# Scatter side of the expert phase on the GpSimd queue: row-number buffers, loop unrolling and waits around the accumulating DMAs

A Trainium2 kernel in raw Bass, reviewed for correctness before it was run.

## The reference

~~~python
import numpy as np
import jax
import jax.numpy as jnp
def _softmax(x, axis=-1):
    return jax.nn.softmax(x, axis=axis)
def _gelu(x):
    return jax.nn.gelu(x, approximate=True)
def _silu(x):
    return jax.nn.silu(x)
def _sigmoid(x):
    return jax.nn.sigmoid(x)
def _layernorm(x, axis=-1, eps=1e-05):
    m = jnp.mean(x, axis=axis, keepdims=True)
    v = jnp.var(x, axis=axis, keepdims=True)
    return (x - m) / jnp.sqrt(v + eps)
def _scatter_add(tgt, idx, src, axis=0):
    return tgt.at[idx].add(src)
def _segment_sum(src, seg, n):
    return jax.ops.segment_sum(src, seg, n)
kernel_name = 'mk_seq_preln_d1_jaxref_r4_a7e169'
def setup_inputs(seed: int=0):
    np.random.seed(seed)
    _w = jnp.asarray
    def _L0_attn_setup():
        import jax, jax.numpy as jnp
        import numpy as np
        B, N, E, H = (1, 1024, 512, 16)
        D = E // H
        DEGREE = 4
        LN_EPS = 1e-05
        ROPE_BASE = 10000.0
        def rope_cos_sin(n, d):
            inv_freq = 1.0 / ROPE_BASE ** (jnp.arange(0, d, 2, dtype=jnp.float32) / d)
            t = jnp.arange(n, dtype=jnp.float32)[:, None] * inv_freq[None, :]
            return (jnp.cos(t), jnp.sin(t))
        def apply_rope(x, cos, sin):
            x1, x2 = jnp.split(x, 2, axis=-1)
            c = cos[None, :, None, :]
            s = sin[None, :, None, :]
            return jnp.concatenate([x1 * c - x2 * s, x1 * s + x2 * c], axis=-1)
        def layernorm(x, scale, bias, eps=LN_EPS):
            m = jnp.mean(x, axis=-1, keepdims=True)
            v = jnp.var(x, axis=-1, keepdims=True)
            return (x - m) * jax.lax.rsqrt(v + eps) * scale + bias
        def polynomial_attention(q, k, v, degree, is_causal):
            a = jnp.einsum('bhnd,bhmd->bhnm', q, k) ** degree
            if is_causal:
                a = jnp.tril(a)
            denom = jnp.sum(a, axis=-1, keepdims=True)
            return jnp.einsum('bhnm,bhmd->bhnd', a / denom, v)
        key = jax.random.key(seed)
        k0, k1, k2 = jax.random.split(key, 3)
        x = jax.random.normal(k0, (B, N, E), dtype=jnp.float32)
        w_qkv = jax.random.normal(k1, (E, 3 * E), dtype=jnp.float32) * (1.0 / np.sqrt(E))
        w_out = jax.random.normal(k2, (E, E), dtype=jnp.float32) * (1.0 / np.sqrt(E))
        ln_scale = jnp.ones((D,), dtype=jnp.float32)
        ln_bias = jnp.zeros((D,), dtype=jnp.float32)
        return {'x': x, 'w_qkv': w_qkv, 'w_out': w_out, 'ln_scale': ln_scale, 'ln_bias': ln_bias}
    _L0_attn_in = _L0_attn_setup()
    def _L0_ffn_setup():
        import jax, jax.numpy as jnp
        import numpy as np
        NUM_EXPERTS = 16
        TOP_K = 4
        N_GROUP = 4
        TOPK_GROUP = 2
        SCALING = 2.5
        def _route(x, gate_weight, expert_bias):
            logits = x @ gate_weight.T
            scores = jax.nn.sigmoid(logits)
            biased = scores + expert_bias[None, :]
            T = x.shape[0]
            gsz = NUM_EXPERTS // N_GROUP
            grp = biased.reshape(T, N_GROUP, gsz)
            top2, _ = jax.lax.top_k(grp, 2)
            group_scores = top2.sum(-1)
            _, gidx = jax.lax.top_k(group_scores, TOPK_GROUP)
            gmask = jax.nn.one_hot(gidx, N_GROUP, dtype=scores.dtype).sum(1)
            emask = jnp.repeat(gmask, gsz, axis=1)
            masked = jnp.where(emask > 0, biased, -jnp.inf)
            _, sel = jax.lax.top_k(masked, TOP_K)
            w = jnp.take_along_axis(scores, sel, axis=1)
            w = w / (w.sum(-1, keepdims=True) + 1e-20)
            return (w * SCALING, sel)
        def _moe(x, w, sel, gate_proj, up_proj, down_proj):
            cw = (jax.nn.one_hot(sel, NUM_EXPERTS, dtype=x.dtype) * w[..., None]).sum(1)
            def body(acc, inp):
                g, u, d, we = inp
                y = jax.nn.silu(x @ g.T) * (x @ u.T) @ d.T
                return (acc + we[:, None] * y, None)
            out, _ = jax.lax.scan(body, jnp.zeros_like(x), (gate_proj, up_proj, down_proj, cw.T))
            return out
        key = jax.random.key(seed)
        ks = jax.random.split(key, 9)
        B, S, H, I = (2, 256, 512, 256)
        w = lambda k, shape: jax.random.normal(k, shape, jnp.float32) * 0.02
        return {'hidden_states': jax.random.normal(ks[0], (B, S, H), jnp.float32), 'gate_weight': w(ks[1], (NUM_EXPERTS, H)), 'expert_bias': jnp.zeros((NUM_EXPERTS,), jnp.float32), 'gate_proj': w(ks[2], (NUM_EXPERTS, I, H)), 'up_proj': w(ks[3], (NUM_EXPERTS, I, H)), 'down_proj': w(ks[4], (NUM_EXPERTS, H, I)), 'shared_gate': w(ks[5], (I, H)), 'shared_up': w(ks[6], (I, H)), 'shared_down': w(ks[7], (H, I))}
    _L0_ffn_in = _L0_ffn_setup()
    _d = {'L0_attn_x': _L0_attn_in['x'], 'L0_attn_w_qkv': _L0_attn_in['w_qkv'], 'L0_attn_w_out': _L0_attn_in['w_out'], 'L0_attn_ln_scale': _L0_attn_in['ln_scale'], 'L0_attn_ln_bias': _L0_attn_in['ln_bias'], 'L0_ffn_gate_weight': _L0_ffn_in['gate_weight'], 'L0_ffn_expert_bias': _L0_ffn_in['expert_bias'], 'L0_ffn_gate_proj': _L0_ffn_in['gate_proj'], 'L0_ffn_up_proj': _L0_ffn_in['up_proj'], 'L0_ffn_down_proj': _L0_ffn_in['down_proj'], 'L0_ffn_shared_gate': _L0_ffn_in['shared_gate'], 'L0_ffn_shared_up': _L0_ffn_in['shared_up'], 'L0_ffn_shared_down': _L0_ffn_in['shared_down']}
    _x0 = _d['L0_attn_x']
    _d['L0_attn_x'] = jax.random.normal(jax.random.fold_in(jax.random.key(seed), 1), (4, 512, 512), dtype=_x0.dtype)
    del _x0
    return _d
def reference(L0_attn_x, L0_attn_w_qkv, L0_attn_w_out, L0_attn_ln_scale, L0_attn_ln_bias, L0_ffn_gate_weight, L0_ffn_expert_bias, L0_ffn_gate_proj, L0_ffn_up_proj, L0_ffn_down_proj, L0_ffn_shared_gate, L0_ffn_shared_up, L0_ffn_shared_down):
    def _L0_attn_ref(x, w_qkv, w_out, ln_scale, ln_bias):
        import jax, jax.numpy as jnp
        import numpy as np
        B, N, E, H = (1, 1024, 512, 16)
        D = E // H
        DEGREE = 4
        LN_EPS = 1e-05
        ROPE_BASE = 10000.0
        def rope_cos_sin(n, d):
            inv_freq = 1.0 / ROPE_BASE ** (jnp.arange(0, d, 2, dtype=jnp.float32) / d)
            t = jnp.arange(n, dtype=jnp.float32)[:, None] * inv_freq[None, :]
            return (jnp.cos(t), jnp.sin(t))
        def apply_rope(x, cos, sin):
            x1, x2 = jnp.split(x, 2, axis=-1)
            c = cos[None, :, None, :]
            s = sin[None, :, None, :]
            return jnp.concatenate([x1 * c - x2 * s, x1 * s + x2 * c], axis=-1)
        def layernorm(x, scale, bias, eps=LN_EPS):
            m = jnp.mean(x, axis=-1, keepdims=True)
            v = jnp.var(x, axis=-1, keepdims=True)
            return (x - m) * jax.lax.rsqrt(v + eps) * scale + bias
        def polynomial_attention(q, k, v, degree, is_causal):
            a = jnp.einsum('bhnd,bhmd->bhnm', q, k) ** degree
            if is_causal:
                a = jnp.tril(a)
            denom = jnp.sum(a, axis=-1, keepdims=True)
            return jnp.einsum('bhnm,bhmd->bhnd', a / denom, v)
        b, n, e = x.shape
        proj = x @ w_qkv
        q, k, v = jnp.split(proj, 3, axis=-1)
        q = q.reshape(b, n, H, D)
        k = k.reshape(b, n, H, D)
        v = v.reshape(b, n, H, D)
        cos, sin = rope_cos_sin(n, D)
        q = apply_rope(q, cos, sin)
        k = apply_rope(k, cos, sin)
        q = q.transpose(0, 2, 1, 3)
        k = k.transpose(0, 2, 1, 3)
        v = v.transpose(0, 2, 1, 3)
        q = layernorm(q, ln_scale, ln_bias)
        k = layernorm(k, ln_scale, ln_bias)
        out = polynomial_attention(q, k, v, DEGREE, True)
        out = out.transpose(0, 2, 1, 3).reshape(b, n, e)
        out = out @ w_out
        return out
    def _L0_ffn_ref(hidden_states, gate_weight, expert_bias, gate_proj, up_proj, down_proj, shared_gate, shared_up, shared_down):
        import jax, jax.numpy as jnp
        import numpy as np
        NUM_EXPERTS = 16
        TOP_K = 4
        N_GROUP = 4
        TOPK_GROUP = 2
        SCALING = 2.5
        def _route(x, gate_weight, expert_bias):
            logits = x @ gate_weight.T
            scores = jax.nn.sigmoid(logits)
            biased = scores + expert_bias[None, :]
            T = x.shape[0]
            gsz = NUM_EXPERTS // N_GROUP
            grp = biased.reshape(T, N_GROUP, gsz)
            top2, _ = jax.lax.top_k(grp, 2)
            group_scores = top2.sum(-1)
            _, gidx = jax.lax.top_k(group_scores, TOPK_GROUP)
            gmask = jax.nn.one_hot(gidx, N_GROUP, dtype=scores.dtype).sum(1)
            emask = jnp.repeat(gmask, gsz, axis=1)
            masked = jnp.where(emask > 0, biased, -jnp.inf)
            _, sel = jax.lax.top_k(masked, TOP_K)
            w = jnp.take_along_axis(scores, sel, axis=1)
            w = w / (w.sum(-1, keepdims=True) + 1e-20)
            return (w * SCALING, sel)
        def _moe(x, w, sel, gate_proj, up_proj, down_proj):
            cw = (jax.nn.one_hot(sel, NUM_EXPERTS, dtype=x.dtype) * w[..., None]).sum(1)
            def body(acc, inp):
                g, u, d, we = inp
                y = jax.nn.silu(x @ g.T) * (x @ u.T) @ d.T
                return (acc + we[:, None] * y, None)
            out, _ = jax.lax.scan(body, jnp.zeros_like(x), (gate_proj, up_proj, down_proj, cw.T))
            return out
        B, S, H = hidden_states.shape
        x = hidden_states.reshape(-1, H)
        w, sel = _route(x, gate_weight, expert_bias)
        out = _moe(x, w, sel, gate_proj, up_proj, down_proj)
        shared = jax.nn.silu(x @ shared_gate.T) * (x @ shared_up.T) @ shared_down.T
        return (out + shared).reshape(B, S, H)
    x = L0_attn_x
    x = x + _L0_attn_ref(_layernorm(x, axis=-1), L0_attn_w_qkv, L0_attn_w_out, L0_attn_ln_scale, L0_attn_ln_bias)
    x = x + _L0_ffn_ref(_layernorm(x, axis=-1), L0_ffn_gate_weight, L0_ffn_expert_bias, L0_ffn_gate_proj, L0_ffn_up_proj, L0_ffn_down_proj, L0_ffn_shared_gate, L0_ffn_shared_up, L0_ffn_shared_down)
    return x
_drawn_inputs = setup_inputs
def setup_inputs(seed=0):
    import zlib
    import numpy as np
    out = dict(_drawn_inputs(seed))
    spreads = {'L0_attn_ln_scale': (1.0, 0.2),
     'L0_attn_ln_bias': (0.0, 0.1),
     'L0_ffn_expert_bias': (0.0, 0.1)}
    factors = {}
    for name, (base, spread) in spreads.items():
        noise = np.random.default_rng([zlib.crc32(name.encode()), seed]).standard_normal(out[name].shape)
        drawn = base * np.exp(spread * noise) if base else spread * noise
        out[name] = jnp.asarray(drawn.astype(out[name].dtype))
    for name, factor in factors.items():
        out[name] = (out[name] * factor).astype(out[name].dtype)
    return out
~~~

## The kernel before

This version passed the check below.

Parts that the change does not touch are left out, as marked.

~~~python
from contextlib import ExitStack
import numpy as np
import concourse.bass as bass
from concourse import mybir
F32 = mybir.dt.float32
F16 = mybir.dt.float16
I32 = mybir.dt.int32
ALU = mybir.AluOpType
ACT = mybir.ActivationFunctionType
AX_X = mybir.AxisListType.X
P = 128
B, N, E = 4, 512, 512
H, D = 16, 32
HG = P // D
NG = H // HG
T = B * N
MB = N // P
EC = E // P
NX, TOPK, NGR, GTOP = 16, 4, 4, 2
GSZ = NX // NGR
FF = 256
FC = FF // P
ROUTE_SCALE = 2.5
EPS = 1e-5
TB = T // P
RT = T * TOPK // P + NX
NT = TB + RT
WC = 32
XW = E + WC
XS, WS = 1024.0, 256.0
QS = 64.0
HMAX = 4096.0
NC6 = EC + FC
HC = NC6 // 2
PIECE = HC * E // 2
JB = T // P
NCOL = NX * JB
CH = NCOL // P
NEG = 1.0e30
class Tile:
    def __init__(self, r, lo):
        self.r, self.lo, self.par = r, lo, lo % 2
    def at(self, d=0):
        return self.lo + d if self.r is None else self.r * 2 + (self.lo + d)
    def plus(self, d):
        return Tile(self.r, self.lo + d)
    def uses(self, d=0):
        return self.lo // 2 + 1 + d if self.r is None else self.r + (self.lo // 2 + 1 + d)
    def is_(self, n):
        return self.r is None and self.lo == n
    def below(self, n):
        return self.r is None and self.lo < n
    def shared(self):
        return self.lo < TB
def tile_pairs(eng, lo, hi, step):
    with eng.Fori(0, (hi - lo) // 2) as r:
        step(Tile(r, lo))
        step(Tile(r, lo + 1))
def constants():
    c = {}
    inv = (1.0 / np.float32(10000.0) ** (np.arange(0, D, 2, dtype=np.float32) / np.float32(D))).astype(np.float32)
    t = np.arange(N, dtype=np.float32)[:, None] * inv[None, :]
    cos, sin = np.cos(t).astype(np.float32), np.sin(t).astype(np.float32)
    lay = lambda a: a.reshape(MB, P, D).transpose(1, 0, 2)
    c["rope_cos"] = lay(np.concatenate([cos, cos], 1))
    c["rope_sin"] = lay(np.concatenate([-sin, sin], 1))
    c["ident"] = np.eye(P)
    c["ident16"] = np.eye(P)
    i = np.arange(P)
    c["causal"] = i[:, None] <= i[None, :]
    c["before"] = i[:, None] < i[None, :]
    e = np.arange(NX)
    c["tie16"] = np.tile((e[None, :] < e[:, None]).reshape(1, NX * NX), (P, 1))
    g = np.arange(NGR)
    c["tie4"] = np.tile((g[None, :] < g[:, None]).reshape(1, NGR * NGR), (P, 1))
    c["iota"] = np.tile(np.arange(NCOL)[None, :], (P, 1))
    col = np.arange(NCOL).reshape(CH, P).T
    c["col_piece"] = col % JB
    c["col_onehot"] = (col // JB)[:, :, None] == e[None, None, :]
    c["col_id"] = np.repeat((col // JB + 1)[:, :, None], P, 2)
    c["token"] = np.arange(1, T + 1).reshape(TB, P).T
    c["free_row"] = (T + 1 + np.arange(P))[:, None]
    return {k: np.ascontiguousarray(v.reshape(P, -1).astype(np.float32)) for k, v in c.items()}
def build(nc, x, w_qkv, w_out, ln_scale, ln_bias, gate_w, expert_bias, w_experts, cst, out):
    ctx = ExitStack()
    with ctx:
        sb = lambda n, s, d=F32: ctx.enter_context(nc.sbuf_tensor(n, s, d))
        sem = lambda n: ctx.enter_context(nc.semaphore(n))
        x1_dram = nc.dram_tensor("x1_scratch", [TB, P, E], F32, kind="Internal").ap()
        xn_dram = nc.dram_tensor("xn_scratch", [T + P, XW], I32, kind="Internal").ap()
        w16_dram = nc.dram_tensor("w16_scratch", [(NX + 1) * P, 2, NC6, E], F16, kind="Internal").ap()
        EW = EC * 2 * FF
        arena = sb("arena", [P, (NX + 1) * EW])
        EARLY = 5
        SPLIT = 3
        stage = arena[:, EARLY * EW:EARLY * EW + 2 * HC * E].rearrange("p (j n) -> p j n", j=2)
        halves = arena[:, EARLY * EW + 2 * HC * E:EARLY * EW + 4 * HC * E].bitcast(F16).rearrange(
            "p (j h n) -> p j h n", j=2, h=2)
        top = [(EARLY + SPLIT) * EW]
        def over(shape):
            n = int(np.prod(shape))
            a = arena[:, top[0]:top[0] + n]
            top[0] += n
            assert top[0] <= (NX + 1) * EW
            return a.rearrange("p (a b) -> p a b", a=shape[0]) if len(shape) == 2 else a
        gu = arena[:].bitcast(F16).rearrange("p (e h c n) -> p e h c n", e=NX + 1, h=2, c=EC)
        wqkv = over([EC, 3 * E])
# ... lines 108 to 112 left out
        C = {k: sb("c_" + k, [P, v.shape[1]]) for k, v in cst.items()}
# ... lines 114 to 122 left out
        seen = sb("seen", [P, MB + 1, NX])
        row_id = sb("row_id", [P, RT], I32)
        expert_id = sb("expert_id", [P, RT], I32)
        oh4 = sb("oh4", [P, MB * TOPK * NX])
        tmp4 = sb("tmp4", [P, MB])
        tile_hot = sb("tile_hot", [P, CH, RT])
        d16, d16i, d2 = sb("d16", [P, 2, NX]), sb("d16i", [P, 2, NX], I32), sb("d2", [P, 3, CH])
        free = sb("free", [P, RT])
        att = ExitStack()
        sa = lambda n, s, d=F32: att.enter_context(nc.sbuf_tensor(n, s, d))
        xin = sa("xin", [P, MB, E])
        vtok = sa("vtok", [P, MB, E])
        qkn = sa("qkn", [P, 2 * E])
        s_p4 = sa("s_p4", [P, 2, HG, N])
        t1, t2 = s_sq[:, 0:2, :].rearrange("p j n -> p (j n)"), s_sq[:, 2:4, :].rearrange("p j n -> p (j n)")
        xn2 = s_p4[:, 0]
        qk32 = s_p4[:, 1, 2:4, :]
        x2T = s_p4[:, 1, 0:2, :].rearrange("p j (c n) -> p j c n", c=EC)
        ra = sa("ra", [P, MB * TOPK, P], F16)
        rb = sa("rb", [P, MB * TOPK, NCOL], F16)
        cmp = rb[:].rearrange("p i n -> p (i n)").bitcast(F32)
        cmp1, cmp2 = cmp[:, 0:MB * NX * NX], cmp[:, MB * NX * NX:2 * MB * NX * NX]
        st = sa("st", [P, MB, 6])
        mv = sa("mv", [P, MB, 2])
        sd = sa("sd", [P, MB])
        logit = sa("logit", [P, MB * NX])
        first = sa("first", [P, 3, MB])
        hs = sa("hs", [P, 3, 2 * H])
        rec = qkn[:, 0:N]
        xn16 = vtok[:].rearrange("p m e -> p (m e)").bitcast(F16).rearrange("p (m h e) -> p m h e", m=MB, h=2)
        attT = xnT
        sc, bi, mb, rank, ws = (sa(n, [P, MB, NX]) for n in ("sc", "bi", "mb", "rank", "ws"))
        sel = sa("sel", [P, MB, NX])
        gp = sa("gp", [P, 8, MB * NGR * 2])
        ek = sa("ek", [P, MB, TOPK])
        ki = sa("ki", [P, 3, MB * TOPK], I32)
        kf = sa("kf", [P, 2, MB * TOPK])
        tok4 = sa("tok4", [P, MB])
        att.close()
        moe = ExitStack()
        sm = lambda n, s, d=F32: moe.enter_context(nc.sbuf_tensor(n, s, d))
        xg = sm("xg", [P, 2, XW], I32)
        hT = sm("hT", [P, 2, 2 * FC, P], F16)
        x1r = sm("x1r", [P, 2, E])
        wd = sm("wd", [P, 2, 2, FC, E], F16)
        xgT = sm("xgT", [P, 2, 2 * EC, P], F16)
        sg = sm("sg", [P, 2, FF])
        hh = sm("hh", [P, 2, FF])
        h16 = sm("h16", [P, 2, 2, FF], F16)
        hsc = sm("hsc", [P, 2, 4])
        yy = sm("yy", [P, 2, E])
        gidx = sm("gidx", [P, 2], I32)
        sidx = sm("sidx", [P, 2], I32)
        wr = sm("wr", [P, 2])
        moe.close()
        bank = [ctx.enter_context(nc.psum_tensor(f"bank{i}", [P, 512], F32)) for i in range(8)]
        quad = lambda bk: bk[:].rearrange("p (c n) -> p c n", c=4)
        oct16 = lambda bk: bk[:].bitcast(F16).rearrange("p (c n) -> p c n", c=8)
        consts_in, wqkv_in, wout_in, experts_in = map(sem, ("consts_in", "wqkv_in", "wout_in", "experts_in"))
        stage_in = [sem("stage_in0"), sem("stage_in1")]
        halves_out = [sem("halves_out0"), sem("halves_out1")]
        hi_done, lo_done, xhi_done, xn16_ready, up_used = map(sem, (
            "hi_done", "lo_done", "xhi_done", "xn16_ready", "up_used"))
        xin_in, xres_in, x1_out, xn2_out = map(sem, ("xin_in", "xres_in", "x1_out", "xn2_out"))
        memset_done = sem("memset_done")
        var1, std1, xn_ready = sem("var1"), sem("std1"), sem("xn_ready")
        xT_ps, xT_sb, qkv_ps = sem("xT_ps"), sem("xT_sb"), sem("qkv_ps")
        rope_parts, centred, squares, hvar, hstd, qkn_ready = map(sem, (
            "rope_parts", "centred", "squares", "hvar", "hstd", "qkn_ready"))
        v_sb, qkT_ps, qkT_sb = sem("v_sb"), sem("qkT_ps"), sem("qkT_sb")
        qk_lo, high_written, norm_known, logits_sb = map(sem, ("qk_lo", "high_written", "norm_known", "logits_sb"))
        p4_done = [sem("p4_done_even"), sem("p4_done_odd")]
        scores_ps, sq_done, p4_masked, pv_done, att_done = map(sem, (
            "scores_ps", "sq_done", "p4_masked", "pv_done", "att_done"))
        proj_ps, x1_ready, var2, std2, xn2_ready = map(sem, ("proj_ps", "x1_ready", "var2", "std2", "xn2_ready"))
        x2T_ps, x2T_sb, logits_ps, scores_sig, sel_ready, pos_ps, ab_ready, tab_ps = map(sem, (
            "x2T_ps", "x2T_sb", "logits_ps", "scores_sig", "sel_ready", "pos_ps", "ab_ready", "tab_ps"))
        count_ps, tiles_known, ids_ps, ids_ready = map(sem, (
            "count_ps", "tiles_known", "ids_ps", "ids_ready"))
        weights_ready, weights_out, zeros_out, weights_here = map(sem, (
            "weights_ready", "weights_out", "zeros_out", "weights_here"))
        numbers = sem("numbers")
        xg_in = [sem("xg_in0"), sem("xg_in1")]
        rows_in = [sem("rows_in0"), sem("rows_in1")]
        wd_in = [sem("wd_in0"), sem("wd_in1")]
        added = sem("added")
        gT_ps, gT_sb, gu_ps, silu_done, h_ready, hT_ps, hT_sb, y_ps, y_sb = map(sem, (
            "gT_ps", "gT_sb", "gu_ps", "silu_done", "h_ready", "hT_ps", "hT_sb", "y_ps", "y_sb"))
        x1r_in = [sem("x1r_in0"), sem("x1r_in1")]
        fin_out = [sem("fin_out0"), sem("fin_out1")]
        ident_in = sem("ident_in")
        NCST = len(cst) - 1 + 6
        block = ctx.enter_context(nc.Block())
        FIRST = 11
        def all_tiles(eng, step, routing):
            for t in range(FIRST):
                step(Tile(None, t))
                routing(t)
            tile_pairs(eng, FIRST, TB - 1, step)
            for t in range(TB - 1, TB + 3):
                step(Tile(None, t))
            tile_pairs(eng, TB + 3, NT - 1, step)
            step(Tile(None, NT - 1))
        @block.sync
        def _(sp):
# ... lines 228 to 233 left out
            for j in range(HG):
                if j < 2:
                    sp.dma_start(ln_s[64 * j:64 * j + 64, :], ln_scale[64 * j:64 * j + 64, :]).then_inc(consts_in, 16)
                else:
                    sp.dma_start(ln_b[64 * j - 128:64 * j - 64, :], ln_bias[64 * j - 128:64 * j - 64, :]).then_inc(consts_in, 16)
            sp.dma_start(gwT[:], gate_w).then_inc(consts_in, 16)
# ... lines 240 to 243 left out
            zeros = s_p4[:, 0, 0:2, :].rearrange("p j n -> p (j n)")
            sp.dma_start(xn_dram[T:T + P, :], zeros[:, 0:XW].bitcast(I32)).then_inc(weights_out, 16)
            sp.dma_start(out[T:T + P, :], zeros[:, 0:E]).then_inc(zeros_out, 16)
            def load_half(n):
# ... lines 248 to 256 left out
            def load_expert(e):
                sp.dma_start(gu[:, bass.ds(e, 1)].rearrange("p a h c n -> p (a h) (c n)"),
                             w16_dram[bass.ds(e * P, P), :, 0:EC, :].rearrange("p h c n -> p h (c n)")
                             ).then_inc(experts_in, 16)
            def store_weights(b):
                sp.wait_ge(weights_ready, b + 1)
                sp.dma_start(xn_dram[N * b:N * b + N, E:XW].rearrange("(m p) e -> p m e", p=P),
                             wrow[:].bitcast(I32)).then_inc(weights_out, 16)
            def load_rows(t):
                k = t.par
                if not t.below(2):
                    sp.wait_ge(gT_ps, t.at(-1))
                sp.dma_start(xg[:, k, 0:E], xn_dram[bass.ds(t.at() * P, P), 0:E]).then_inc(rows_in[k], 16)
            NH = 2 * (NX + 1)
            load_half(0)
            load_half(1)
            for b in range(B):
# ... lines 274 to 293 left out
                sp.dma_start(xn_dram[N * b:N * b + N, 0:E].rearrange("(m p) e -> p m e", p=P),
                             xn16.rearrange("p m h e -> p m (h e)").bitcast(I32)).then_inc(xn2_out, 16)
                if b + 1 < B:
                    sp.wait_ge(x1_out, 16 * (b + 1))
                    sp.dma_start(xres[:], x[b + 1]).then_inc(xres_in, 16)
            def load_residual(t):
                sp.dma_start(x1r[:, t.par], x1_dram[bass.ds(t.at(), 1)].rearrange("m p e -> p (m e)")
                             ).then_inc(x1r_in[t.par], 16)
            def store_result(t):
                sp.wait_ge(y_sb, t.at(1))
                sp.dma_start(out[bass.ds(t.at() * P, P), :], yy[:, t.par]).then_inc(fin_out[t.par], 16)
            def load_down(t):
                k = t.par
                if not t.below(2):
                    sp.wait_ge(y_ps, t.at(-1))
                e = 0 if t.shared() else sp.value_load(expert_id[0:1, bass.ds(t.at(-TB), 1)], min_val=0, max_val=NX)
                sp.dma_start(wd[:, k].rearrange("p h c n -> p h (c n)"),
                             w16_dram[bass.ds(e * P, P), :, EC:NC6, :].rearrange("p h c n -> p h (c n)")
                             ).then_inc(wd_in[k], 16)
            def shared_step(t):
                if t.r is not None or t.lo < TB - 2:
                    load_rows(t.plus(2))
                if not t.below(3):
                    store_result(t.plus(-3))
                    load_residual(t.plus(-1))
            def shared_and_expert(t):
                shared_step(t)
# ... lines 321 to 329 left out
            APART = NX - EARLY - SPLIT
            for t in (1, 2):
                shared_and_expert(Tile(None, t))
            tile_pairs(sp, 3, 1 + APART, shared_and_expert)
            for n in range(NH - 2, NH):
                store_half(n)
# ... lines 336 to 348 left out
            store_result(Tile(None, TB - 1))
            tile_pairs(sp, TB + 2, NT, load_down)
        @block.tensor
        def _(pe):
# ... lines 353 to 360 left out
            def qkv(b, m):
                pe.wait_ge(xT_sb, b * MB + (m + 1))
                for w in range(3):
                    if m:
                        pe.wait_ge(*((rope_parts, b * MB + m) if w < 2 else (v_sb, b * MB + m)))
                    for c in range(EC):
                        mm = pe.matmul(bank[w][:], xnT[:, c, m * P:m * P + P], wqkv[:, c, w * E:w * E + E],
# ... lines 368 to 398 left out
            def sequence(b, before):
                if before is not None:
                    pe.wait_ge(x1_ready, b * MB)
                pe.wait_ge(wqkv_in, 16)
                pe.wait_ge(consts_in, 16 * NCST)
                pe.wait_ge(memset_done, 1)
                for m in range(MB):
                    qkv(b, m)
                    if m:
                        qk_transposes(b, m - 1)
                    if before is not None and m == 2:
                        pe.wait_ge(xT_sb, b * MB + MB)
                        for k in range(2):
                            transposed_rows(before, xn2, xn2_ready, k, x2T_ps, x2T_sb)
                if before is not None:
                    logits(before, 0)
                    for m in range(2, MB):
# ... lines 416 to 421 left out
                for i in range(NG * MB + 1):
                    if i < NG * MB:
                        g, kb = divmod(i, MB)
                        order = [(n, j) for n in range(3) for j in range(HG)]
                        for n, j in order:
                            if i and n == 0:
                                pe.wait_ge(sq_done, b * (NG * MB * HG) + (HG * (i - 1) + j + 1))
                            if i == 0 and n == 0 and j == 3 and before is not None:
                                pe.wait_ge(logits_sb, b)
                            r, kh, qh = slice(D * j, D * j + D), n // 2, n % 2
# ... lines 432 to 477 left out
            def gather_T(t):
                k = t.par
                if t.shared():
                    pe.wait_ge(rows_in[k], t.uses() * 16)
                else:
                    pe.wait_ge(xg_in[k], t.plus(-TB).uses() * 16)
                if not t.below(2):
                    pe.wait_ge(gT_sb, t.at(-1))
# ... lines 486 to 488 left out
            def gate_up(t, e, chunks):
                k = t.par
                for c in chunks:
                    for xh, wh in ((0, 0), (0, 1), (1, 0)):
                        w = gu[:, 0, wh, c, :] if e is None else gu[:, bass.ds(e, 1), wh, c, :]
                        mm = pe.matmul(bank[2 + k][:], xgT[:, k, xh * EC + c, :], w,
                                       start=(c == 0 and xh + wh == 0), stop=(c == EC - 1 and xh == 1))
                return mm
            def hidden_T(t):
                k = t.par
                pe.wait_ge(h_ready, t.at(1))
                if not t.below(1):
# ... lines 501 to 504 left out
            def down(t):
                k = t.par
                pe.wait_ge(hT_sb, t.at(1))
                pe.wait_ge(wd_in[k], 16 if t.shared() else t.plus(-TB).uses(1) * 16)
                if not t.below(2):
                    pe.wait_ge(y_sb, t.at(-1))
                for c in range(FC):
                    for hh_, wh in ((0, 0), (0, 1), (1, 0)):
                        mm = pe.matmul(bank[5 + k][:], hT[:, k, hh_ * FC + c, :], wd[:, k, wh, c, :],
                                       start=(c == 0 and hh_ + wh == 0), stop=(c == FC - 1 and hh_ == 1))
                mm.then_inc(y_ps, 1)
            def step(t):
                if t.is_(TB):
                    pe.wait_ge(ids_ready, 1)
                    pe.wait_ge(experts_in, 16 * (NX + 1))
                e = None if t.shared() else pe.value_load(expert_id[0:1, bass.ds(t.at(-TB), 1)], min_val=0, max_val=NX)
                pe.wait_ge(gT_sb, t.at(1))
                if not t.below(2):
                    pe.wait_ge(h_ready, t.at(-1))
                gate_up(t, e, range(EC - 1))
                if not t.is_(0):
                    hidden_T(t.plus(-1))
                gate_up(t, e, range(EC - 1, EC)).then_inc(gu_ps, 1)
                if not t.is_(NT - 1):
                    gather_T(t.plus(1))
                if not t.is_(0):
                    down(t.plus(-1))
            def routing(t):
                if t == 3:
# ... lines 534 to 548 left out
            gather_T(Tile(None, 0))
            all_tiles(pe, step, routing)
            hidden_T(Tile(None, NT - 1))
            down(Tile(None, NT - 1))
        @block.scalar
        def _(act):
# ... lines 555 to 596 left out
            def sequence(b, before):
                for m in range(MB):
                    act.wait_ge(qkv_ps, b * (3 * MB) + (3 * m + 3))
                    if m == 0 and before is not None:
                        act.wait_ge(xn2_out, b * 16)
                    act.activation(vtok[:, m, :], bank[2][:], ACT.Copy).then_inc(v_sb, 1)
                    if m:
                        qkT(b, m - 1)
                    if before is not None and m == MB - 1:
                        copy_rows(before, 0)
                        copy_rows(before, 1)
# ... lines 608 to 610 left out
                    act.activation(hs[:, 1, :], hs[:, 0, :], ACT.Sqrt, bias=eps[:, 0:1], scale=1.0 / D).then_inc(hstd, 1)
                if before is not None:
                    copy_rows(before, 2)
                    copy_rows(before, 3)
                qkT(b, MB - 1)
                if before is not None:
                    copy_logits(before)
                def fourth(i, j):
# ... lines 619 to 623 left out
                for i in range(NG * MB):
# ... lines 625 to 633 left out
                    fourth(i, 3)
                    if i == 0 and before is not None:
                        gate_scores(before)
                    split_next(b, i)
# ... lines 638 to 655 left out
            sequence(0, None)
            with act.Fori(0, B - 1) as r:
                sequence(r + 1, r)
            for m in range(MB):
# ... lines 660 to 662 left out
            def copy_hidden(t):
                k = t.par
                act.wait_ge(hT_ps, t.at(1))
                if not t.below(2):
                    act.wait_ge(y_ps, t.at(-1))
                act.activation(hT[:, k], oct16(bank[4])[:, 0:2 * FC], ACT.Copy).then_inc(hT_sb, 1)
            def copy_T(t):
                k = t.par
                act.wait_ge(gT_ps, t.at(1))
                if not t.below(2):
                    act.wait_ge(gu_ps, t.at(-1))
                act.activation(xgT[:, k], oct16(bank[k]), ACT.Copy).then_inc(gT_sb, 1)
            def step(t):
                k = t.par
                if not t.is_(0):
                    copy_hidden(t.plus(-1))
                act.wait_ge(gu_ps, t.at(1))
                if not t.below(2):
                    act.wait_ge(up_used, t.at(-1))
                act.activation(sg[:, k], bank[2 + k][:, 0:FF], ACT.Silu, scale=1.0 / (XS * WS)).then_inc(silu_done, 1)
                if not t.is_(NT - 1):
                    copy_T(t.plus(1))
            act.wait_ge(xn16_ready, B)
            copy_T(Tile(None, 0))
            all_tiles(act, step, lambda t: split_next(B, t) if t < 4 else None)
            copy_hidden(Tile(None, NT - 1))
        @block.gpsimd
        def _(pool):
            pool.memset(eps[:], EPS)
            pool.memset(ones[:], 1.0)
            pool.memset(seen[:, 0, :], 0.0)
            pool.memset(slot_tab[:], 0.0)
            pool.memset(wrow[:], 0.0)
            pool.memset(s_p4[:, 0, 0:2, :], 0.0)
            pool.drain()
            pool.memset(tile_hot[:], 0.0).then_inc(memset_done, 1)
            pool.wait_ge(consts_in, 16 * NCST)
            def sequence(b):
                for i in range(NG * MB):
                    for j in range(HG):
                        pool.wait_ge(p4_done[j % 2], b * (NG * MB * 2) + (2 * i + j // 2 + 1))
                        d = s_p4[:, i % 2, j, 0:P]
                        pool.tensor_tensor(d, d, C["causal"][:], ALU.mult).then_inc(p4_masked, 1)
                    split_lo(b, i)
            def split_lo(b, i):
                j, q = i // 2 % 2, i % 2
                a = slice(q * PIECE, q * PIECE + PIECE)
                pool.wait_ge(hi_done, b * (NG * MB) + (i + 1))
                pool.tensor_tensor(halves[:, j, 1, a], stage[:, j, a], halves[:, j, 0, a], ALU.subtract
                                   ).then_inc(lo_done, 1)
            sequence(0)
            with pool.Fori(0, B - 1) as r:
                sequence(r + 1)
            for i in range(4):
                split_lo(B, i)
            def weight(t):
                k = t.par
                pool.wait_ge(gT_ps, t.at(1))
                pool.wait_ge(h_ready, t.at(-1))
                e = pool.value_load(expert_id[0:1, bass.ds(t.at(-TB), 1)], min_val=0, max_val=NX)
                pool.tensor_copy(wr[:, k:k + 1], xg[:, k, E:XW].bitcast(F32)[:, bass.ds(e, 1)]
                                 ).then_inc(weights_here, 1)
            def gather_numbers(t, again=False):
                if not t.below(TB + 2):
                    pool.wait_ge(xg_in[t.par], t.plus(-TB).uses(0 if again else -1) * 16)
                pool.tensor_copy(gidx[:, t.par:t.par + 1], row_id[:, bass.ds(t.at(-TB), 1)]).then_inc(numbers, 1)
            def scatter_numbers(t):
                pool.tensor_copy(sidx[:, t.par:t.par + 1], row_id[:, bass.ds(t.at(-TB), 1)]).then_inc(numbers, 1)
            def gather(t):
                k = t.par
                pool.indirect_dma_start(out=xg[:, k], out_offset=None, in_=xn_dram,
                                        in_offset=bass.IndirectOffsetOnAxis(ap=gidx[:, k:k + 1], axis=0)
                                        ).then_inc(xg_in[k], 16)
            def scatter(t):
                k = t.par
                pool.indirect_dma_start(out=out, out_offset=bass.IndirectOffsetOnAxis(ap=sidx[:, k:k + 1], axis=0),
                                        in_=yy[:, k], in_offset=None, compute_op=ALU.add).then_inc(added, 16)
            def weight_and_rows(t):
                weight(t.plus(-2))
                pool.wait_ge(weights_here, t.at(-1 - TB))
                pool.wait_ge(numbers, t.at(-1 - TB) * 2 if not t.below(TB + 4) else t.at(2 - TB))
                if t.is_(NT - 1):
                    gather_numbers(t.plus(-1), again=True)
                else:
                    gather_numbers(t.plus(1))
                gather(t)
            def step(t):
                weight_and_rows(t)
                pool.wait_ge(y_sb, t.at(-3))
                pool.wait_ge(added, t.at(-4 - TB) * 16)
                scatter_numbers(t.plus(-3))
                scatter(t.plus(-4))
            pool.wait_ge(ids_ready, 1)
            gather_numbers(Tile(None, TB))
            pool.wait_ge(xn2_out, 16 * B)
            pool.wait_ge(weights_out, 16 * (B + 1))
            pool.wait_ge(gT_ps, TB - 1)
            pool.wait_ge(numbers, 1)
            gather_numbers(Tile(None, TB + 1))
            gather(Tile(None, TB))
            pool.wait_ge(gT_ps, TB)
            pool.wait_ge(numbers, 2)
            scatter_numbers(Tile(None, TB))
            gather(Tile(None, TB + 1))
            gather_numbers(Tile(None, TB + 2))
            for t in range(TB + 2, TB + 4):
                weight_and_rows(Tile(None, t))
            for k in range(2):
                pool.wait_ge(fin_out[k], 16 * TB // 2)
            pool.wait_ge(zeros_out, 16)
            t = Tile(None, TB + 4)
            weight_and_rows(t)
            pool.wait_ge(y_sb, t.at(-3))
            scatter_numbers(t.plus(-3))
            scatter(t.plus(-4))
            step(Tile(None, TB + 5))
            tile_pairs(pool, TB + 6, NT - 2, step)
            step(Tile(None, NT - 2))
            step(Tile(None, NT - 1))
            for t in range(NT, NT + 4):
                t = Tile(None, t)
                if t.below(NT + 2):
                    weight(t.plus(-2))
                pool.wait_ge(y_sb, t.at(-3))
                pool.wait_ge(added, t.at(-4 - TB) * 16)
                pool.wait_ge(numbers, RT + t.at(-2 - TB))
                if t.below(NT + 3):
                    scatter_numbers(t.plus(-3))
                else:
                    gather_numbers(t.plus(-4), again=True)
                scatter(t.plus(-4))
            pool.wait_ge(added, 16 * RT)
        @block.vector
        def _(dve):
            heads = lambda a: a.rearrange("p (h d) -> p h d", d=D)
            per_head = lambda a: a.unsqueeze(2).to_broadcast([P, 2 * H, D])
            def norm_stats(m, src, last):
                dve.bn_stats(st[:, m, :], src[:, m, :])
                if last is not None:
                    dve.drain()
                    for k in range(MB):
                        i = dve.bn_aggr(mv[:, k, :], st[:, k, :])
                    i.then_inc(last, 1)
            def normed(dst, src, ready):
                dve.reciprocal(sd[:], sd[:])
                dve.drain()
                for m in range(MB):
                    dve.tensor_scalar(dst[:, m, :], src[:, m, :], mv[:, m, 0:1], sd[:, m:m + 1],
                                      ALU.subtract, ALU.mult).then_inc(ready, 1)
            fl = lambda a: a.rearrange("p m e -> p (m e)")
            n1, n2 = MB * NGR, MB * NGR * 2
            oh = oh4[:].rearrange("p (m k e) -> p m k e", m=MB, k=TOPK)
            row = lambda a: a.unsqueeze(2).to_broadcast([P, MB, TOPK, NX])
            member = lambda a: a.unsqueeze(2).to_broadcast([P, n1, GSZ])
            groups = lambda a: fl(a).rearrange("p (g s) -> p g s", s=GSZ)
            def compare(val, n):
                q = "p (m e f) -> p m e f"
                c1 = cmp1[:, 0:MB * n * n].rearrange(q, m=MB, e=n)
                c2 = cmp2[:, 0:MB * n * n].rearrange(q, m=MB, e=n)
                f = val.unsqueeze(2).to_broadcast([P, MB, n, n])
                e = val.unsqueeze(3).to_broadcast([P, MB, n, n])
                dve.tensor_tensor(c1, f, e, ALU.is_gt)
                dve.tensor_tensor(c2, f, e, ALU.is_equal)
                dve.drain()
            def ranks(dst, n, tie):
                q = "p (m e f) -> p m e f"
                c1 = cmp1[:, 0:MB * n * n].rearrange(q, m=MB, e=n)
                c2 = cmp2[:, 0:MB * n * n].rearrange(q, m=MB, e=n)
                dve.tensor_tensor(c2, c2, tie.rearrange("p (e f) -> p e f", e=n).unsqueeze(1).to_broadcast(
                    [P, MB, n, n]), ALU.mult)
                dve.drain()
                dve.tensor_tensor(c1, c1, c2, ALU.add)
                dve.drain()
                dve.tensor_reduce(dst, c1, AX_X, ALU.add)
                dve.drain()
            def group_sums(b):
                dve.tensor_copy(tok4[:], C["token"][:, bass.ds(b * MB, MB)])
                dve.wait_ge(scores_sig, b + 1)
                dve.tensor_tensor(bi[:], sc[:], ebias[:].unsqueeze(1).to_broadcast([P, MB, NX]), ALU.add)
# ... lines 842 to 928 left out
            def first_norm_stats(n):
                dve.wait_ge(xin_in, n * 16)
                for m in range(MB):
                    norm_stats(m, xin, var1 if m == MB - 1 else None)
            def first_norm(n):
                dve.wait_ge(std1, n)
# ... lines 935 to 948 left out
            def sequence(b, before):
                for m in range(MB):
# ... lines 951 to 953 left out
                    for w in range(2):
                        ps, a1, a2 = heads(bank[w][:]), heads(t1[:, w * E:w * E + E]), heads(t2[:, w * E:w * E + E])
                        dve.tensor_tensor(a1, ps, cos, ALU.mult)
                        for h in range(2):
                            lo, hi = h * D // 2, (1 - h) * D // 2
                            sin = C["rope_sin"][:, m * D + lo:m * D + lo + D // 2].unsqueeze(1).to_broadcast([P, H, D // 2])
                            i = dve.tensor_tensor(a2[:, :, lo:lo + D // 2], ps[:, :, hi:hi + D // 2], sin, ALU.mult)
                    i.then_inc(rope_parts, 1)
                    dve.drain()
# ... lines 963 to 980 left out
                for i in range(NG * MB):
# ... lines 982 to 988 left out
                    if i and kb == 0:
                        finish(b, i // MB - 1)
                    if before is not None:
                        if i == 1:
                            group_sums(before)
# ... lines 994 to 1011 left out
                finish(b, NG - 1)
                if before is not None:
                    add_table(before)
                dve.wait_ge(xres_in, b * 16 + 16)
# ... lines 1016 to 1019 left out
                for m in range(MB):
                    norm_stats(m, xres, var2 if m == MB - 1 else None)
                dve.wait_ge(std2, b + 1)
                normed(xn2, xres, xn2_ready)
# ... lines 1024 to 1037 left out
            sequence(0, None)
            with dve.Fori(0, B - 1) as r:
                sequence(r + 1, r)
            group_sums(B - 1)
# ... lines 1042 to 1076 left out
            def find_rows():
# ... lines 1078 to 1083 left out
                dve.drain()
                dve.tensor_copy(row_id[:], free[:]).then_inc(ids_ready, 1)
            def routing(t):
                b = B - 1
# ... lines 1088 to 1130 left out
            def output(t):
                k = t.par
                if t.shared():
# ... lines 1134 to 1137 left out
                    dve.scalar_tensor_tensor(out=yy[:, k], in0=bank[5 + k][:], scalar=hsc[:, k, 3:4], in1=x1r[:, k],
                                             op0=ALU.mult, op1=ALU.add).then_inc(y_sb, 1)
                    return
                if t.below(TB + 2):
                    dve.wait_ge(fin_out[k], 16 * TB // 2)
                else:
                    dve.wait_ge(added, t.at(-TB - 1) * 16)
                dve.wait_ge(y_ps, t.at(1))
                dve.tensor_scalar(yy[:, k], bank[5 + k][:], hsc[:, k, 3:4], None, ALU.mult).then_inc(y_sb, 1)
            def step(t):
                hidden(t)
                if not t.is_(0):
# ... lines 1150 to 1152 left out
def kernel(**inputs):
# ... lines 1154 to 1163 left out
    arrays = {
# ... lines 1165 to 1167 left out
        "ln_scale": put(np.tile(a["attn_ln_scale"], HG)[:, None]),
        "ln_bias": put(np.tile(a["attn_ln_bias"], HG)[:, None]),
        "gate_w": put(a["ffn_gate_weight"].T.reshape(EC, P, NX).transpose(1, 0, 2)),
        "expert_bias": put(np.tile(a["ffn_expert_bias"][None, :], (P, 1))),
# ... lines 1172 to 1175 left out
    dram = lambda n, v: nc.dram_tensor(n, v.shape, F32, kind="ExternalInput").ap()
    aps = {k: dram(k, v) for k, v in arrays.items()}
    cst = {k: dram("const_" + k, v) for k, v in consts.items()}
    out = nc.dram_tensor("out", (T + P, E), F32, kind="ExternalOutput").ap()
# ... lines 1180 to 1184 left out
~~~

## The change

The change lets GpSimd run further ahead in the expert phase. The row numbers of the scatters get four slots instead of two, so copying the next numbers no longer has to wait for the scatter just issued. The main GpSimd loop is unrolled by four so that each tile's slot is a build-time constant, and the wait on `added` is relaxed by one tile. At the start and in the tail, the number copies move ahead of the waits for the result rows.

~~~diff
--- before.py
+++ after.py
@@ -37,16 +37,17 @@
 NCOL = NX * JB
 CH = NCOL // P
 NEG = 1.0e30
 class Tile:
-    def __init__(self, r, lo):
-        self.r, self.lo, self.par = r, lo, lo % 2
+    def __init__(self, r, lo, step=2):
+        self.r, self.lo, self.step, self.par, self.quarter = r, lo, step, lo % 2, lo % 4
     def at(self, d=0):
-        return self.lo + d if self.r is None else self.r * 2 + (self.lo + d)
+        return self.lo + d if self.r is None else self.r * self.step + (self.lo + d)
     def plus(self, d):
-        return Tile(self.r, self.lo + d)
+        return Tile(self.r, self.lo + d, self.step)
     def uses(self, d=0):
-        return self.lo // 2 + 1 + d if self.r is None else self.r + (self.lo // 2 + 1 + d)
+        n = self.lo // 2 + 1 + d
+        return n if self.r is None else self.r + n if self.step == 2 else self.r * (self.step // 2) + n
     def is_(self, n):
         return self.r is None and self.lo == n
     def below(self, n):
         return self.r is None and self.lo < n
@@ -55,8 +56,12 @@
 def tile_pairs(eng, lo, hi, step):
     with eng.Fori(0, (hi - lo) // 2) as r:
         step(Tile(r, lo))
         step(Tile(r, lo + 1))
+def tile_fours(eng, lo, hi, step):
+    with eng.Fori(0, (hi - lo) // 4) as r:
+        for k in range(4):
+            step(Tile(r, lo + k, 4))
 def constants():
     c = {}
     inv = (1.0 / np.float32(10000.0) ** (np.arange(0, D, 2, dtype=np.float32) / np.float32(D))).astype(np.float32)
     t = np.arange(N, dtype=np.float32)[:, None] * inv[None, :]
@@ -171,10 +176,11 @@
         h16 = sm("h16", [P, 2, 2, FF], F16)
         hsc = sm("hsc", [P, 2, 4])
         yy = sm("yy", [P, 2, E])
         gidx = sm("gidx", [P, 2], I32)
-        sidx = sm("sidx", [P, 2], I32)
+        sidx = sm("sidx", [P, 4], I32)
         wr = sm("wr", [P, 2])
+        turn = sm("turn", [P, 1])
         moe.close()
         bank = [ctx.enter_context(nc.psum_tensor(f"bank{i}", [P, 512], F32)) for i in range(8)]
         quad = lambda bk: bk[:].rearrange("p (c n) -> p c n", c=4)
         oct16 = lambda bk: bk[:].bitcast(F16).rearrange("p (c n) -> p c n", c=8)
@@ -726,17 +732,17 @@
                 if not t.below(TB + 2):
                     pool.wait_ge(xg_in[t.par], t.plus(-TB).uses(0 if again else -1) * 16)
                 pool.tensor_copy(gidx[:, t.par:t.par + 1], row_id[:, bass.ds(t.at(-TB), 1)]).then_inc(numbers, 1)
             def scatter_numbers(t):
-                pool.tensor_copy(sidx[:, t.par:t.par + 1], row_id[:, bass.ds(t.at(-TB), 1)]).then_inc(numbers, 1)
+                pool.tensor_copy(sidx[:, t.quarter:t.quarter + 1], row_id[:, bass.ds(t.at(-TB), 1)]).then_inc(numbers, 1)
             def gather(t):
                 k = t.par
                 pool.indirect_dma_start(out=xg[:, k], out_offset=None, in_=xn_dram,
                                         in_offset=bass.IndirectOffsetOnAxis(ap=gidx[:, k:k + 1], axis=0)
                                         ).then_inc(xg_in[k], 16)
             def scatter(t):
-                k = t.par
-                pool.indirect_dma_start(out=out, out_offset=bass.IndirectOffsetOnAxis(ap=sidx[:, k:k + 1], axis=0),
+                k, q = t.par, t.quarter
+                pool.indirect_dma_start(out=out, out_offset=bass.IndirectOffsetOnAxis(ap=sidx[:, q:q + 1], axis=0),
                                         in_=yy[:, k], in_offset=None, compute_op=ALU.add).then_inc(added, 16)
             def weight_and_rows(t):
                 weight(t.plus(-2))
                 pool.wait_ge(weights_here, t.at(-1 - TB))
@@ -748,9 +754,9 @@
                 gather(t)
             def step(t):
                 weight_and_rows(t)
                 pool.wait_ge(y_sb, t.at(-3))
-                pool.wait_ge(added, t.at(-4 - TB) * 16)
+                pool.wait_ge(added, t.at(-5 - TB) * 16)
                 scatter_numbers(t.plus(-3))
                 scatter(t.plus(-4))
             pool.wait_ge(ids_ready, 1)
             gather_numbers(Tile(None, TB))
@@ -771,26 +777,26 @@
                 pool.wait_ge(fin_out[k], 16 * TB // 2)
             pool.wait_ge(zeros_out, 16)
             t = Tile(None, TB + 4)
             weight_and_rows(t)
+            scatter_numbers(t.plus(-3))
             pool.wait_ge(y_sb, t.at(-3))
-            scatter_numbers(t.plus(-3))
             scatter(t.plus(-4))
             step(Tile(None, TB + 5))
-            tile_pairs(pool, TB + 6, NT - 2, step)
+            tile_fours(pool, TB + 6, NT - 2, step)
             step(Tile(None, NT - 2))
             step(Tile(None, NT - 1))
             for t in range(NT, NT + 4):
                 t = Tile(None, t)
                 if t.below(NT + 2):
                     weight(t.plus(-2))
-                pool.wait_ge(y_sb, t.at(-3))
-                pool.wait_ge(added, t.at(-4 - TB) * 16)
                 pool.wait_ge(numbers, RT + t.at(-2 - TB))
                 if t.below(NT + 3):
                     scatter_numbers(t.plus(-3))
                 else:
                     gather_numbers(t.plus(-4), again=True)
+                pool.wait_ge(y_sb, t.at(-3))
+                pool.wait_ge(added, t.at(-4 - TB) * 16)
                 scatter(t.plus(-4))
             pool.wait_ge(added, 16 * RT)
         @block.vector
         def _(dve):
~~~

## The check

The check is the build for the chip, then a run in the instruction-level simulator with its race detector on. The run must end, and the outputs must be finite and agree with the reference within bounds. The ways it can end:

A. it passes
B. a data race: two accesses to the same memory (SBUF, PSUM or DRAM) that nothing orders, a PSUM bank conflict among them
C. a semaphore race: a wait that different increments can meet, or an increment or clear that is not ordered with a wait and can change what the wait sees
D. deadlock or hang: instructions wait on each other for ever, whether the build finds the cycle, the simulator stops, or the run times out
E. NaN or inf turns up in an output or on the way
F. wrong values: finite, but they differ from the reference by more than the check allows
G. a read of memory that was never written or still holds another tile's data, or an access out of bounds
H. the build refuses the kernel: no space, an operand or instruction that the hardware rules do not allow, or a check of the builder such as low-precision accumulation
I. the chip stops the program with an error

## The review, before the run

Sizes: T = 2048, TB = 16, RT = 80, NT = 96.

**Loop and tile arithmetic: safe.** `tile_fours(pool, TB + 6, NT - 2, step)` covers tiles 22 to 93, which is 72 tiles or 18 trips of four. `at()` gives 4r + lo, and `uses()` gives 2r + lo//2 + 1 + d. `plus` carries `step` along. Because 4r does not change lo % 4, `quarter` and `par` hold on every trip. Other engines keep step 2 and never read `quarter`.

**`numbers`: safe.**
- Before step(21) there are 8 increments, and the wait is (21-17)*2 = 8.
- Each step adds two, so every wait in the loop covers all earlier copies. That includes `scatter_numbers(t-4)`, made in step t-1 and used by `scatter(t-4)`.
- Before tile NT there are 81 gather copies and 77 scatter copies, 158 in all. The tail waits for RT + 78 = 158, then 159, 160 and 161.

**`sidx` reuse: covered if `added` means what it says.** `scatter_numbers(t-3)` overwrites the slot of `scatter(t-7)`. The wait `t.at(-5 - TB) * 16` counts the scatters through t-6. In the tail, slot 1 (tile 93) was last used by tile 89, which the wait of step 95 (74*16) includes. The early copy at TB+4 writes the unused slot 1.

**`yy` reuse.** `output(t)` waits for `added` at (t-TB-1)*16, the scatters through t-2. Two slots suffice under the same condition on `added`.

**`gidx`, `xg`, `wr`: unchanged.** Their parity semaphores and waits are as before. `turn` is allocated and used nowhere in the change.

**`out` in DRAM: the least trusted place.** Formerly `pool.wait_ge(added, t.at(-4 - TB) * 16)` stood before `scatter(t-4)`, so every earlier scatter had landed. That wait protected `sidx`, but it also kept the read-modify-write DMAs on `out` one at a time.

In step(21) the wait is now for 0, and `scatter(17)` is issued with nothing awaited from `scatter(16)`. `y_sb` >= 18 brings no order, because `output(17)` takes the `fin_out` branch and does not wait on `added`. In general `y_sb` >= t-3 implies only that the scatters through t-6 are done, so `scatter(t-5)` and `scatter(t-4)` may run together. `gT_ps`, `h_ready`, `numbers` and `weights_here` give no edge from one scatter to the next.

Both DMAs use `compute_op=ALU.add` on the same tensor. The Trainium skill (DMA: Bandwidth & Descriptors) says an accumulate reads its destination and writes it later with nothing held in between, and that a shared queue does not order two DMAs.

Tiles of one expert hold different tokens, but neighbouring tiles of different experts can share a token. Padding lanes all go to the spare rows from T on, and wholly padded tiles near the end may be neighbours there. A detector that takes the whole `out` operand sees the conflict already at tiles 16 and 17.

**`added` as a counter: second suspicion.** With two scatters in flight on one semaphore, a wait for 16n can be met by a mixture of both DMAs' increments. The DVE wait in `output` is exposed. Other double-buffered streams here use one semaphore per parity (`xg_in`, `fin_out`); `added` does not. If the detector resolves indirect rows exactly, tiles 16 and 17 are probably disjoint, and this complaint would come first. If it sees whole operands, the memory access precedes the increment and the data race comes first.

**Tail: safe.** It keeps `t.at(-4 - TB) * 16` directly before `scatter`, so the last scatters are serial again.

**Other modes.** No wait exceeds the increments that come, and the change only relaxes a wait and moves number copies ahead of waits, so it brings no hang. `sidx` grows by 8 bytes per partition and `turn` adds 4. Numerics change if additions are lost or a slot of `yy` is overwritten too early.

Chances: A 20, B 43, C 29, D 2, E 1, F 3, G 1, H 1, I 0.

Forecast: B.

## The result

The version failed with a semaphore race.

~~~text
SemaphoreRace: DVE (I-6948) waits for semaphore $172 added >= 16, which can be met by Pool (I-5239) (incremented it to 16) and also by Pool (I-5270) (incremented it to 32): on hardware the wait may pass after either.
~~~

## Why

**The fault.** `added` is one semaphore for all scatters, and each scatter adds 16 to it. In `step(t)` the change turned `pool.wait_ge(added, t.at(-4 - TB) * 16)` into `pool.wait_ge(added, t.at(-5 - TB) * 16)`. Tile 16 is the first scattered, so t - 20 scatters have been issued before `scatter(t.plus(-4))`. The old wait asked for all of them. The new wait asks for one fewer, so two scatters can be in flight on one counter.

**The order of events, with TB = 16.**
- At tile TB + 4 = 20, GpSimd issues `scatter(16)`, which takes `added` to 16.
- `step(Tile(None, TB + 5))` is tile 21. Its wait on `added` is (21 - 5 - 16) * 16 = 0, which holds nothing back. Its wait `y_sb >= 18` needs only `output(17)`, which takes the `t.below(TB + 2)` branch and waits on `fin_out`. So `scatter(17)` is issued with nothing awaited from `scatter(16)`; it takes `added` to 32.
- On the vector engine, `dve.wait_ge(added, t.at(-TB - 1) * 16)` equals 16 only for `output(18)`. It protects `yy[:, 0]`, which `scatter(16)` reads and `output(18)` overwrites.

The message fits these three: the DVE wait for `added >= 16`, the Pool increment to 16 and the Pool increment to 32. The two increments are unordered, so the wait may be met without `scatter(16)` being complete. Nothing makes `scatter(17)` wait for `output(18)` either, since it needs only the result of tile 17.

In the version before, tile 21 waited for 16, so the second increment could come only after the first scatter was complete. The same DVE wait then had one meaning, and that version passed.

The fault is not confined to the start. The DVE wait of `output(19)` is for 32, and `scatter(18)` can be issued with nothing awaited from `scatter(17)`. In the tail, tile NT = 96 waits for 76 * 16 when exactly 76 scatters, 16 to 91, have been issued, so that wait is unambiguous.

**Repair (not run).** No repair is shown. The smallest is to restore `t.at(-4 - TB) * 16` in `step`. It can also stand after `scatter_numbers(t.plus(-3))`, directly before `scatter(t.plus(-4))`, as the tail now has it. The copy reuses the slot of `scatter(t-7)`, and the restored wait of the previous tile already covers the scatters through t - 6. The four `sidx` slots, the unrolling by four and the early copies could therefore stay.

That repair would remove the cause, because each scatter would again start only when every earlier one had finished. It would also serialise the accumulates into `out`. Two parity semaphores for `added` would give each wait a single meaning, but would leave two accumulating DMAs on `out` in flight together. That is not a full cure where neighbouring tiles name the same row.

The four-slot `sidx`, `quarter`, the `step` field of `Tile`, `tile_fours` and the unused `turn` have nothing to do with the message.

**Not settled.** The report does not show whether the detector would also object to the overlapping accumulates on `out`, nor whether it compares the rows of an indirect DMA or the whole operand. It names instructions, not tiles; the tiles above come from the values 16 and 32. The line that calls `output` is left out, so its loop trip is not stated.

## On a chip

Yes, it can do harm: the Trainium skill (DMA: Bandwidth & Descriptors) says each of 16 DMA engines posts its own +1, so with two DMAs in flight on one semaphore a count can be reached before the earlier one has landed. By the code, `output(18)` could then overwrite `yy[:, 0]` while `scatter(16)` still reads it, and by the same page overlapping accumulates on one row of `out` can lose additions. No run on a chip is shown.

## The review in hindsight

The review named the cause but chose another letter. It found that `step(21)` waits for 0 and that `scatter(17)` starts beside `scatter(16)`. It also saw that "a wait for 16n can be met by a mixture of both DMAs' increments", with the DVE wait in `output` exposed.

The step that went wrong is the weight put on "If it sees whole operands, the memory access precedes the increment and the data race comes first." That rests on how the detector treats indirect row numbers, which nothing shown before the run settles. The review gave the other branch itself, that tiles 16 and 17 are probably disjoint and the counter complaint would come first, yet put more weight on the data race.

The code could not decide the detector's behaviour. It did show that the counter fault needs no assumption about rows: `t.at(-TB - 1) * 16` is 16 at tile 18, while two unordered increments can be outstanding. The data race on `out` needed two tiles to conflict, or a detector that ignores row numbers. Working the DVE wait out at tile 18 might have put the more certain complaint first.

## What to carry to other kernels

When a wait on a DMA's completion semaphore is relaxed, compare its value with the number of DMAs already issued on that semaphore. If it asks for less than all of them, recheck every wait on that counter, on every engine, since it may be met by the wrong DMA. Look also for what else the old wait ordered: a wait that guarded an index buffer may also have kept accumulating DMAs on one destination from overlapping. Extra buffer slots do not replace that order, and a semaphore per slot can make the count clear, provided no slot's next DMA is issued before its last one has been awaited, but it does not serialise the accumulates.
